# A change to a kernel

A Trainium2 kernel in raw Bass. Each change is traced through the code before it is run; then its result is given, and at the end why.

## The inputs

From the reference program:

~~~python
kernel_name = 'mk_gnn_ffn_d1_gnn_r8_b69f6c'
~~~

The reference program's inputs, by name, type and shape:

~~~text
x: float32 [6250, 256]
src: int32 [106250]
dst: int32 [106250]
edge_attr3_1x1: float32 [106250, 1, 1]
L0_gnn_W: float32 [256, 256]
L0_gnn_w_att_src: float32 [1, 4, 64]
L0_gnn_w_att_dst: float32 [1, 4, 64]
L0_ffn_Wr: float32 [256, 8]
L0_ffn_br: float32 [8]
L0_ffn_W1: float32 [8, 256, 256]
L0_ffn_b1: float32 [8, 256]
L0_ffn_g1: float32 [8, 256]
L0_ffn_be1: float32 [8, 256]
L0_ffn_m1: float32 [8, 256]
L0_ffn_v1: float32 [8, 256]
L0_ffn_W2: float32 [8, 256, 256]
L0_ffn_b2: float32 [8, 256]
L0_ffn_g2: float32 [8, 256]
L0_ffn_be2: float32 [8, 256]
L0_ffn_m2: float32 [8, 256]
L0_ffn_v2: float32 [8, 256]
L0_ffn_Wo: float32 [8, 256, 256]
L0_ffn_bo: float32 [8, 256]
~~~

## The kernel

This version passes the check below. Parts that the changes do not touch are left out, as marked.

~~~python
from contextlib import ExitStack
import concourse.bass as bass
from concourse import mybir
ALU = mybir.AluOpType
ACT = mybir.ActivationFunctionType
AX = mybir.AxisListType
F32 = mybir.dt.float32
I32 = mybir.dt.int32
U32 = mybir.dt.uint32
F32R = mybir.dt.float32r
BF16 = mybir.dt.bfloat16
P = 128
NT = 125
D = 256
KC = D // P
H = 4
# ... lines 17 to 19 left out
TE = 18
# ... lines 21 to 26 left out
BIG = 1e37
TINY = 1e-30
RING = 2
# ... lines 30 to 35 left out
MAXIMA_STEPS = 16
SUMS_STEPS = 16
GATE_STEPS = 3
class Pair:
    def __init__(self, k, off):
        self.k, self.off = k, off
    @property
    def n(self):
        return self.off if isinstance(self.k, int) else self.k * 2 + self.off
    @property
    def half(self):
        return self.off // 2 if isinstance(self.k, int) else self.k + self.off // 2
    @property
    def par(self):
        return self.off % 2
    def begins(self, d):
        return isinstance(self.k, int) and self.off < d
    def within(self, count):
        return not isinstance(self.k, int) or self.off < count
    def __add__(self, d):
        return Pair(self.k, self.off + d)
def over_pairs(eng, lo, hi, body, peel=0, tail=0):
    first, hi = lo, hi - tail
    for n in range(peel):
        if first < hi:
            body(Pair(0, first))
            first += 1
    turns = (hi - first) // 2
    if turns > 0:
        with eng.Fori(0, turns) as k:
            body(Pair(k, first))
            body(Pair(k, first + 1))
    for n in range(hi - (hi - first) % 2, hi + tail):
        body(Pair(0, n))
def over_stages(eng, pairs, body, tail=0):
    body(None, None, Pair(0, 0), (0, 0, 0))
    body(None, Pair(0, 0), None, (1, 0, 0))
    body(None, None, Pair(0, 1), (1, 1, 0))
    over_pairs(eng, 0, pairs - 2, lambda f: body(f, f + 1, f + 2, (f.n + 2, f.n + 1, f.n)), peel=1, tail=tail)
    body(Pair(0, pairs - 2), Pair(0, pairs - 1), None, (pairs, pairs - 1, pairs - 2))
    body(Pair(0, pairs - 1), None, None, (pairs, pairs, pairs - 1))
def before(f, s, steps):
    return (f, s - steps) if s >= steps else (f + -1, s - steps + EX)
class Chain:
    def __init__(self, eng, sem):
        self.eng, self.sem, self.base, self.count = eng, sem, 0, 0
    def start(self, base):
        self.base, self.count = base, 0
    def did(self, ins):
        ins.then_inc(self.sem, 1)
        self.count += 1
    def settle(self, alone=None):
        self.eng.wait_ge(self.sem, self.base + self.count)
        if alone is not None:
            self.eng.sem_inc(alone, 1)
def gnn_ffn_kernel(nc, x, src, dst, dist, W, att_src, att_dst, Wr, br, W1, b1, g1, be1, m1, v1, W2, b2, g2, be2,
# ... lines 92 to 94 left out
    TILES = N // NT
    NP = TILES // 2
    EB = E // NT
    assert NP * 2 * NT == N and EB * NT == E and TILES + 1 <= P and NP >= 4
    EPAD = (-(E + WIN)) % P
    PADDED = E + WIN + EPAD
    with ExitStack() as ctx:
        def sb(name, shape, dt=F32):
            return ctx.enter_context(nc.sbuf_tensor(name, shape, dt))
        def bank(name):
            return ctx.enter_context(nc.psum_tensor(name, [P, 512], F32))
        def sem(name):
            return ctx.enter_context(nc.semaphore(name))
# ... lines 108 to 111 left out
        ident = sb("ident", [P, P])
# ... lines 113 to 122 left out
        eps_ln = sb("eps_ln", [P, 1])
# ... lines 124 to 137 left out
        gath = sb("gath", [P, RING, 2, TE, ROW])
# ... lines 139 to 144 left out
        src_win = sb("src_win", [P, RING, 2, TE], U32)
        dst_win = sb("dst_win", [P, RING, 2, TE], I32)
        dist_win = sb("dist_win", [P, RING, 2, TE])
        x_res = sb("x_res", [P, RING, 2, D])
# ... lines 149 to 158 left out
        nval = sb("nval", [P, 2, TH])
        nmax = sb("nmax", [P, 2, H])
        zmax = sb("zmax", [P, 2, H])
        edm = sb("edm", [P, 2, 2 * H])
        edm_rest = sb("edm_rest", [P, 2, 2 * H])
        edm_parts = sb("edm_parts", [P, PARTS, 2, 2 * H], BF16)
        z = sb("z", [P, 2 * TE, H])
        lz = sb("lz", [P, 2 * TE, H])
        wgt = sb("wgt", [P, 2 * TE, H])
        rden = sb("rden", [P, 2, H])
        stats = sb("stats", [P, 2, 6])
# ... lines 170 to 175 stand in the diff
        rsub = sb("rsub", [P, 2, EX])
        rexp = sb("rexp", [P, 2, EX])
        rmax = sb("rmax", [P, 2])
        rsum = sb("rsum", [P, 2])
        rinv = sb("rinv", [P, 2])
        gate = sb("gate", [P, RING, 2, EX])
        gate_t = sb("gate_t", [EX, 2, NT])
        h1 = sb("h1", [P, KC, 2, NT])
        h2 = sb("h2", [P, KC, 2, NT])
        bankA, bankB, bankC = bank("bankA"), bank("bankB"), bank("bankC")
        bankE = [bank("bankE0"), bank("bankE1")]
        bankH1, bankH2, bankY = bank("bankH1"), bank("bankH2"), bank("bankY")
        attn_in, small_in, pads_src = sem("attn_in"), sem("small_in"), sem("pads_src")
        weights_in = sem("weights_in")
        consts = sem("consts")
        dve_step = sem("dve_step")
        act_step = sem("act_step")
        fills = sem("fills")
        wx_ready, bn_turned, bn_sum, bn_root, bn_ready = (
            sem("wx_ready"), sem("bn_turned"), sem("bn_sum"), sem("bn_root"), sem("bn_ready"))
        t_x = [sem("t_x0"), sem("t_x1")]
# ... lines 197 to 204 stand in the diff
        win_in = [sem("win_in0"), sem("win_in1")]
        x_in = [sem("x_in0"), sem("x_in1")]
        dst_row_in = sem("dst_row_in")
        rows_in = [sem("rows_in0"), sem("rows_in1")]
        esrc_kept = sem("esrc_kept")
        ends_ready, onehot_kept = sem("ends_ready"), sem("onehot_kept")
        rel_ready, turn_done, turn_kept, seg_done, back_done = (
            sem("rel_ready"), sem("turn_done"), sem("turn_kept"), sem("seg_done"), sem("back_done"))
        onehot_ready, onehotT_ready, nodes_done, edm_ready, edge_done = (
            sem("onehot_ready"), sem("onehotT_ready"), sem("nodes_done"), sem("edm_ready"), sem("edge_done"))
        logit_ready, ex_ready, msg_ready, hi_ready, lo_ready, agg_done = (
# ... lines 216 to 251 left out
        def general(eng, path):
            eng.wait_ge(p_ready, 1)
            flag = eng.value_load(plan_i[0:1, P:P + 1], min_val=0, max_val=2 * P)
            with eng.If(flag > 0):
                path()
        xin = x_res
        xnt = x1
        ft_rows = gath[:, 0, 0, 0:4, :].rearrange("p (r u) c -> p r u c", r=2)
        dst_all = gath[:, 1, 0, :, :].rearrange("p t c -> p (t c)")[:, 0:EB].bitcast(I32)
# ... lines 261 to 268 left out
        J = TILES + 1
# ... lines 270 to 273 left out
        first_dst = sb("first_dst", [P, J])
# ... lines 275 to 277 left out
        block = ctx.enter_context(nc.Block())
        PER_WIN = 16 * 6
        PER_ROWS = 16 * 2 * TE
        @block.sync
        def _(sp):
            sp.dma_start(wx[:, :, 0:D], W.rearrange("(c k) n -> k c n", k=P)).then_inc(attn_in, 16)
            sp.dma_start(att[:, 0, :], att_src.rearrange("a h c -> a (h c)").broadcast_to([P, D])).then_inc(attn_in, 16)
            sp.dma_start(att[:, 1, :], att_dst.rearrange("a h c -> a (h c)").broadcast_to([P, D])).then_inc(attn_in, 16)
            def load_x(g):
                if not g.begins(2):
                    sp.wait_ge(t_norm, g.n * 2 - 2)
# ... lines 289 to 294 stand in the diff
            sp.dma_start(dist_pad[0:E].rearrange("(a b) -> a b", a=NT),
# ... lines 296 to 302 stand in the diff
            sp.wait_ge(pads_src, 16 * 7)
            sp.dma_start(dst_prev[0:NT, :], dst_pad[0:E].rearrange("(a b) -> a b", a=NT)).then_inc(p_in, 16)
            over_pairs(sp, 2, NP, load_x)
            sp.wait_ge(t_stored[0], 16 * ((NP + 1) // 2))
            sp.wait_ge(t_stored[1], 16 * (NP // 2))
            sp.nop().then_inc(table_ready, 1)
            def path():
                sp.sem_inc(res_free, 1)
                with sp.Fori(0, TILES) as j:
                    sp.wait_ge(res_ready, j + 1)
                    sp.dma_start(table2[bass.ds(j * NT, NT), :], gp_res[0:NT, :]).then_inc(res_stored, 16)
# ... lines 314 to 332 left out
            def load_dst_row(g, c):
                if not g.begins(1) or c:
                    sp.wait_ge(onehotT_ready, g.n * 4 + c)
                    sp.sem_inc(passed, 1)
                first = sp.value_load(plan_i[0:1, bass.ds(g.n * 2 + c // 2, 1)], min_val=0, max_val=E)
                sp.dma_start(dst_row[:], dst_pad[bass.ds(first + 1 + (c % 2) * (WIN // 2), WIN // 2)].rearrange("(a t) -> a t", a=1).broadcast_to([P, WIN // 2])
                             ).then_inc(dst_row_in, 16)
            def store(f):
                sp.wait_ge(y_added, f.n * YS + YS)
                sp.sem_inc(passed, 1)
                sp.dma_start(out_pairs[f.n], x1[0:NT, f.par, :, :]).then_inc(out_stored[f.par], 16)
            load_windows(Pair(0, 0))
            load_dst_row(Pair(0, 0), 0)
            load_windows(Pair(0, 1))
            load_res(Pair(0, 0))
            load_res(Pair(0, 1))
            def body(f, g, a, done):
                reload = g is not None and (g + 2).within(NP)
                if reload:
                    sp.wait_ge(msg_ready, g.n * CHUNKS + 1)
                    sp.sem_inc(passed, 1)
                    load_windows(g + 2)
                if f is not None and not f.begins(1):
                    store(f + -1)
                if a is not None:
                    for c in range(1, 4):
                        load_dst_row(a, c)
                if reload:
                    sp.wait_ge(xn_ready, g.n * 2 + 2)
                    sp.sem_inc(passed, 1)
                    load_res(g + 2)
                if a is not None and (a + 1).within(NP):
                    load_dst_row(a + 1, 0)
            over_stages(sp, NP, body, tail=1)
            store(Pair(0, NP - 1))
            sp.wait_ge(out_stored[0], 16 * ((NP + 1) // 2))
            sp.wait_ge(out_stored[1], 16 * (NP // 2))
        @block.gpsimd
        def _(pool):
            pool.memset(ident[:], 1.0).then_inc(consts, 1)
# ... lines 373 to 375 left out
            pool.memset(eps_ln[:], LN_EPS).then_inc(consts, 1)
            pool.wait_ge(consts, 3)
            pool.affine_select(out=ident[:], in_=ident[:], compare_op=ALU.is_equal, fill=0.0, base=0,
# ... lines 379 to 384 left out
            pool.wait_ge(p_block, 1)
            pool.indirect_dma_start(blk[0:J, :], None, dst.rearrange("(a b) -> a b", a=NT),
                                    bass.IndirectOffsetOnAxis(blk_i[0:J, 0:1].bitcast(U32), 0)).then_inc(p_fetched, 16)
            def path():
                pool.wait_ge(table_ready, 1)
                pool.sem_inc(tile_go, 1)
                with pool.Fori(0, TILES) as j:
                    with pool.Fori(0, CH) as i:
                        pool.wait_ge(max_free, j * CH + i + 1)
                        pool.dma_start(gp_src[:], src_pad[bass.ds(i * P, P)].rearrange("(p a) -> p a", a=1).bitcast(U32)).then_inc(max_in, 16)
                        pool.dma_start(gp_dst_row, dst_pad[bass.ds(i * P + 1, P)].rearrange("(a e) -> a e", a=1).broadcast_to([P, P])).then_inc(max_in, 16)
# ... lines 396 to 400 left out
                    with pool.Fori(0, CH) as i:
# ... lines 402 to 405 left out
                        pool.dma_start(gp_dst_row, dst_pad[bass.ds(i * P + 1, P)].rearrange("(a e) -> a e", a=1).broadcast_to([P, P])).then_inc(sum_in, 16)
# ... lines 407 to 415 left out
            def gather(g):
                pool.wait_ge(win_in[g.par], (g.half + 1) * PER_WIN)
                pool.sem_inc(passed, 1)
                for u in range(2):
                    if not g.begins(2):
# ... lines 421 to 426 left out
            over_pairs(pool, 0, NP, gather, peel=2)
        @block.tensor
        def _(pe):
            pe.wait_ge(consts, 9)
            pe.wait_ge(small_in, 16 * 13)
            for l in range(2):
                mm = pe.transpose(bankC[:, l * 80:l * 80 + 80], bn_rows[0:80, l, :], ident[0:80, 0:80])
            mm.then_inc(bn_turned, 1)
            def turn_x(g):
                pe.wait_ge(t_norm, g.n * 2 + 2)
                if not g.begins(1):
                    pe.wait_ge(t_xT, g.n)
                for u in range(2):
                    for c in range(KC):
                        mm = pe.transpose(bankA[:, (u * KC + c) * NT:(u * KC + c + 1) * NT],
                                          xnt[0:NT, g.par, u, c * P:(c + 1) * P], ident[0:NT, 0:NT])
                mm.then_inc(t_turned, 1)
            def project(g):
                pe.wait_ge(t_xT, g.n + 1)
                if not g.begins(1):
                    pe.wait_ge(t_rows, g.n * 2)
                for u in range(2):
                    for c in range(KC):
                        mm = pe.matmul(bankE[u][0:NT, 0:ROWX], xT[:, g.par, c, u, :], wx[:, c, :],
                                       start=(c == 0), stop=(c == KC - 1))
# ... lines 452 to 463 stand in the diff
            pe.matmul(bankH2[0:1, P:P + 1], bad1[0:NT, :], ones[0:NT, 0:1], start=True, stop=True).then_inc(p_flag, 1)
            def turn_logits(g):
                pe.wait_ge(rel_ready, g.n + 1)
                pe.wait_ge(esrc_kept, g.n + 1)
                for u in range(2):
                    pe.transpose(bankA[0:TH, u * 2 * P:u * 2 * P + P], esrc[:, u, :], ident[:, :])
                    mm = pe.transpose(bankA[0:TH, u * 2 * P + P:(u + 1) * 2 * P],
                                      rel[:, u, :, :].rearrange("p t h -> p (t h)"), ident[:, :])
                mm.then_inc(turn_done, 1)
            def turn_back(g):
                pe.wait_ge(seg_done, g.n + 1)
                for u in range(2):
                    pe.transpose(bankB[:, (u * 2) * TH:(u * 2 + 1) * TH], scan_end[:, u, :], ident[0:TH, 0:TH])
                    mm = pe.transpose(bankB[:, (u * 2 + 1) * TH:(u * 2 + 2) * TH], change[:, u, 1:P + 1],
                                      ident[0:TH, 0:TH])
# ... lines 479 to 512 left out
            def turn_x1(g):
                pe.wait_ge(xn_ready, g.n * 2 + 2)
                for u in range(2):
                    for c in range(KC):
                        mm = pe.transpose(bankA[:, (c * 2 + u) * NT:(c * 2 + u + 1) * NT],
                                          xn[0:NT, u, c * P:(c + 1) * P], ident[0:NT, 0:NT])
# ... lines 519 to 527 left out
            def turn_gate(f):
                pe.wait_ge(gate_ready, f.n + 1)
                for u in range(2):
                    mm = pe.transpose(bankC[0:EX, u * NT:(u + 1) * NT], gate[0:NT, f.par, u, :], ident[0:NT, 0:NT])
                mm.then_inc(gateT_done, 1)
            def out_bias(f):
                pe.wait_ge(gateT_kept, f.n + 1)
                if not f.begins(1):
# ... lines 536 to 548 left out
            def layer1(f, e, between):
                if e or not f.begins(1):
# ... lines 551 to 553 left out
                layer(w1, e, lambda c: xT[:, f.par, c, :, :].rearrange("p u n -> p (u n)"), bankH1, between).then_inc(h1_done, 1)
            def layer2(f, e, between):
                pe.wait_ge(h1_kept, f.n * EX + e + 1)
                if e or not f.begins(1):
                    pe.wait_ge(h2_kept, f.n * EX + e)
                layer(w2, e, lambda c: h1[:, c, :, :].rearrange("p u n -> p (u n)"), bankH2, between).then_inc(h2_done, 1)
            def layer3(f, e, between):
                pe.wait_ge(h2_kept, f.n * EX + e + 1)
                pe.wait_ge(y_added, f.n * YS + e + 1)
                for u in range(2):
                    for c in range(KC):
                        mm = pe.matmul(bankY[0:NT, u * D:(u + 1) * D], h2[:, c, u, :], wo[:, e * KC + c, :],
                                       start=(c == 0), stop=(c == KC - 1))
                        if u * KC + c < 2 * KC - 1:
                            between()
                mm.then_inc(y_done, 1)
            def nothing():
                pass
            def body(f, g, a, done):
                for s in range(EX):
                    small = to_nodes(a) if a is not None and s == 7 else to_edges(g) if g is not None and s == 0 else iter(())
                    def between():
                        for _ in range(SMALL_RUN):
                            next(small, None)
                    if f is not None:
                        layer1(f, s, between if s == 7 else nothing)
                        if s == 0:
                            route(f)
                        if s == 1:
                            turn_gate(f)
                        if s == 2:
                            out_bias(f)
                    if a is not None:
                        if s == 2:
                            turn_logits(a)
                        if s == 4:
                            turn_back(a)
                    if f is not None and (s >= 1 or not f.begins(1)):
                        layer2(*before(f, s, 1), between)
                    if g is not None and s == 7:
                        turn_x1(g)
                    if f is not None and (s >= 2 or not f.begins(1)):
                        layer3(*before(f, s, 2), between)
                    for _ in small:
                        pass
                    if g is not None and 2 <= s < 2 + CHUNKS:
                        aggregate(g, s - 2)
            def path():
                with pe.Fori(0, TILES) as j:
                    pe.wait_ge(tile_go, j + 1)
                    pe.sem_inc(passed, 1)
                    with pe.Fori(0, CH) as i:
                        pe.wait_ge(max_rows, i * 16 + 16)
                        for h in range(H):
                            mm = pe.matmul(bankA[0:NT, h * P:(h + 1) * P], gp_rows[:, D + h:D + h + 1].broadcast_to([P, NT]),
                                           ident[:, :], start=True, stop=True)
# ... lines 610 to 617 left out
            over_stages(pe, NP, body)
            last = Pair(0, NP - 1)
            layer2(last, EX - 1, nothing)
            layer3(last, EX - 2, nothing)
            layer3(last, EX - 1, nothing)
        @block.scalar
        def _(act):
            act.dma_start(wr[:], Wr.rearrange("(c k) e -> k c e", k=P)).then_inc(small_in, 16)
            act.dma_start(br_row[:], br.rearrange("(a e) -> a e", a=1)).then_inc(small_in, 16)
            act.dma_start(bo_rows[:], bo).then_inc(small_in, 16)
            for l, params in enumerate(((b1, g1, be1, m1, v1), (b2, g2, be2, m2, v2))):
                for i, prm in enumerate(params):
                    act.dma_start(bn_rows[16 * i:16 * i + 16, l, :], prm.rearrange("e (c k) -> (e c) k", k=P)).then_inc(small_in, 16)
            for buf, dram in ((w1, W1), (w2, W2), (wo, Wo)):
                act.dma_start(buf[:], dram.rearrange("e (c k) n -> k (e c) n", k=P)).then_inc(weights_in, 16)
# ... lines 633 to 639 stand in the diff
                    act.wait_ge(t_ft, g.n * 2 - 2)
                act.activation(xT[:, g.par, :, :, :].rearrange("p c u n -> p u c n"),
                               bankA[:, 0:2 * KC * NT].rearrange("p (u c n) -> p u c n", u=2, c=KC),
                               ACT.Copy).then_inc(t_xT, 1)
            def keep_rows(g):
                act.wait_ge(t_ft, g.n * 2 + 2)
                if not g.begins(2):
                    act.wait_ge(t_stored[g.par], g.half * 16)
                for u in range(2):
                    act.activation(ft_rows[0:NT, g.par, u, :], bankE[u][0:NT, 0:ROW], ACT.Copy).then_inc(act_step, 1)
                    act.activation(edst[0:NT, bass.ds(g.n * 2 + u, 1), :].rearrange("p a h -> p (a h)"),
# ... lines 651 to 654 left out
            root(Pair(0, 0))
            root(Pair(0, 1))
            keep_xT(Pair(0, 0))
# ... lines 658 to 661 left out
            over_pairs(act, 2, NP, turn, peel=2)
            keep_xT(Pair(0, NP - 1))
            keep_rows(Pair(0, NP - 2))
            keep_rows(Pair(0, NP - 1))
            act.wait_ge(bn_sum, 1)
            act.activation(bn_cols[:, :, 4, :], bn_cols[:, :, 4, :], ACT.Sqrt).then_inc(bn_root, 1)
# ... lines 668 to 674 left out
            def keep_onehot(g, c):
                act.wait_ge(onehot_ready, g.n * 2 + c // 2 + 1)
                if c or not g.begins(1):
# ... lines 678 to 680 left out
            def keep_high(g, c):
                act.wait_ge(msg_ready, g.n * CHUNKS + c + 1)
                if c or not g.begins(1):
# ... lines 684 to 689 left out
            def root1(g, u):
                act.wait_ge(var_ready, g.n * 2 + u + 1)
                act.activation(std[0:NT, u:u + 1], mv[0:NT, u, 1:2], ACT.Sqrt, bias=eps_ln[0:NT, :]).then_inc(std_ready, 1)
# ... lines 693 to 701 left out
            def relu(f, e, l, done, target, source):
                act.wait_ge(done, f.n * EX + e + 1)
                kept = h1_kept if l == 0 else h2_kept
                for hc in range(KC):
                    ins = act.activation(target[:, hc, :, :].rearrange("p u n -> p (u n)"),
                                         source[:, hc * 2 * NT:(hc + 1) * 2 * NT], ACT.Relu,
                                         bias=bn_shift[:, l, e * KC + hc:e * KC + hc + 1],
                                         scale=bn_scale[:, l, e * KC + hc:e * KC + hc + 1])
                ins.then_inc(kept, 1)
            def relu1(f, e):
                if e or not f.begins(1):
                    act.wait_ge(h2_done, f.n * EX + e)
                relu(f, e, 0, h1_done, h1, bankH1)
            def relu2(f, e):
                if e or not f.begins(1):
                    act.wait_ge(y_done, f.n * YS + e + (1 if e else 0))
                relu(f, e, 1, h2_done, h2, bankH2)
            def body(f, g, a, done):
                for s in range(EX):
                    if g is not None and s == 6:
                        root1(g, 0)
                    if g is not None and s == 1:
                        exp_logits(g)
                    if f is not None:
                        if s == 0:
                            exp_route(f)
                        relu1(f, s)
                        if s == 1:
                            keep_gate(f)
                    if a is not None and s == 2:
                        keep_turned(a)
                    if g is not None and s == 7:
                        keep_x1T(g)
                    if f is not None and (s >= 1 or not f.begins(1)):
                        relu2(*before(f, s, 1))
                    if a is not None and s == 1:
                        keep_esrc(a)
                    if g is not None:
                        if 1 <= s < 1 + CHUNKS:
                            keep_high(g, s - 1)
                        if 2 <= s < 1 + CHUNKS:
                            keep_onehot(g, s - 1)
                        if s == 6:
                            root1(g, 1)
                    if a is not None and s == 7:
                        keep_onehot(a, 0)
# ... lines 748 to 754 left out
            over_stages(act, NP, body)
            relu2(Pair(0, NP - 1), EX - 1)
        @block.vector
        def _(dve):
# ... lines 759 to 763 left out
            own.did(dve.tensor_copy(bound[:], bound_i[:]))
            own.did(dve.memset(change[:], 1.0))
            dve.wait_ge(attn_in, 48)
            for c in range(KC):
                for k in range(2):
                    own.did(dve.tensor_tensor(att_prod, wx[:, c, 0:D], att[:, k, :], ALU.mult))
                    own.settle()
                    ins = dve.tensor_reduce(wx[:, c, D + k * H:D + (k + 1) * H],
                                            att_prod.rearrange("p (h c) -> p h c", h=H), AX.X, ALU.add)
                    if c == KC - 1 and k == 1:
                        ins.then_inc(wx_ready, 1)
# ... lines 775 to 804 stand in the diff
            own.settle()
            own.did(dve.tensor_scalar(blkf[0:J, :], coarse[0:J, :], -1.0, 0.0, ALU.add, ALU.max))
# ... lines 807 to 818 stand in the diff
            own.did(dve.tensor_reduce(bad1[0:NT, :], scr2[0:NT, :], AX.X, ALU.max))
            own.settle()
            dve.nop().then_inc(p_row, 1)
            dve.wait_ge(bn_turned, 1)
            own.did(dve.tensor_copy(bn_cols[:].rearrange("p l k c -> p (l k c)"), bankC[:, 0:2 * 5 * EX * KC]))
            own.settle()
            dve.tensor_scalar(bn_cols[:, :, 4, :], bn_cols[:, :, 4, :], BN_EPS, None, ALU.add).then_inc(bn_sum, 1)
            dve.wait_ge(p_flag, 1)
            own.did(dve.tensor_copy(plan_f[:, 0:J], bankH2[0:1, 0:J]))
            own.did(dve.tensor_copy(plan_f[:, P:P + 1], bankH2[0:1, P:P + 1]))
            own.settle()
            own.did(dve.tensor_tensor(plan_f[:, 2 * P:2 * P + TILES], plan_f[:, 1:J], plan_f[:, 0:TILES], ALU.subtract))
# ... lines 831 to 838 left out
            own.did(dve.tensor_copy(plan_i[:, 0:J], plan_f[:, 0:J]))
            own.did(dve.tensor_copy(plan_i[:, P:P + 1], plan_f[:, P:P + 1]))
            own.settle()
            dve.nop().then_inc(p_ready, 1)
            dve.wait_ge(bn_root, 1)
            own.did(dve.reciprocal(bn_cols[:, :, 4, :], bn_cols[:, :, 4, :]))
            own.did(dve.tensor_tensor(bn_shift[:], bn_cols[:, :, 0, :], bn_cols[:, :, 3, :], ALU.subtract))
            own.settle()
            own.did(dve.tensor_tensor(bn_scale[:], bn_cols[:, :, 1, :], bn_cols[:, :, 4, :], ALU.mult))
            own.settle()
            own.did(dve.tensor_tensor(bn_shift[:], bn_shift[:], bn_scale[:], ALU.mult))
# ... lines 850 to 853 left out
            def path():
# ... lines 855 to 857 left out
                with dve.Fori(0, TILES) as j:
# ... lines 859 to 865 left out
                    with dve.Fori(0, CH) as i:
                        mine.start(tile_base + i * MAX_STEPS + 1)
                        dve.wait_ge(max_in, i * 32 + 32)
                        mine.did(dve.tensor_scalar(gp_away[0:NT], gp_dst_row[0:NT], here, -BIG, ALU.not_equal, ALU.mult))
                        dve.wait_ge(max_spread, j * CH + i + 1)
                        mine.settle()
                        mine.did(dve.tensor_tensor(gp_val[0:NT], bankA[0:NT, 0:H * P].rearrange("n (h e) -> n h e", h=H),
                                                   gp_away[0:NT].unsqueeze(1).broadcast_to([NT, H, P]), ALU.add))
# ... lines 874 to 883 left out
                    mine.did(dve.scalar_tensor_tensor(gp_edm[0:NT, H:2 * H], gp_zmax[0:NT], SLOPE, gp_zmax[0:NT], ALU.mult, ALU.max))
                    mine.settle(alone=passed)
                    with dve.Fori(0, CH) as i:
                        mine.start(tile_base + CH * MAX_STEPS + 3 + i * SUM_STEPS)
                        dve.wait_ge(sum_in, i * 64 + 64)
                        mine.did(dve.tensor_scalar(gp_rel[:], gp_dst[:], base[:, bass.ds(j, 1)], None, ALU.subtract))
# ... lines 890 to 896 left out
                        mine.did(dve.scalar_tensor_tensor(gp_l, gp_z, SLOPE, gp_z, ALU.mult, ALU.max))
                        mine.settle()
                        mine.did(dve.tensor_tensor(gp_l, gp_l, bankB[:, H:2 * H], ALU.subtract))
# ... lines 900 to 902 left out
                        mine.did(dve.tensor_scalar(gp_w, gp_rows[:, D:ROW], gp_dist[:], None, ALU.mult))
                        mine.settle()
                        rows = gp_rows[:, 0:D].rearrange("e (h c) -> e h c", h=H)
                        dve.tensor_tensor(rows, rows, gp_w.unsqueeze(2).broadcast_to([P, H, DH]), ALU.mult).then_inc(sum_msg, 1)
# ... lines 907 to 912 left out
                    mine.did(dve.reciprocal(gp_den[0:NT], gp_den[0:NT]))
# ... lines 914 to 916 left out
                    dve.tensor_tensor(gp_res[0:NT, 0:D].rearrange("n (h c) -> n h c", h=H),
                                      gp_acc[0:NT, 0:D].rearrange("n (h c) -> n h c", h=H),
                                      gp_den[0:NT].unsqueeze(2).broadcast_to([NT, H, DH]), ALU.mult).then_inc(res_ready, 1)
# ... lines 920 to 922 left out
            def shift_dst(g):
                dve.wait_ge(win_in[g.par], (g.half + 1) * PER_WIN)
                for u in range(2):
                    ins = dve.tensor_scalar(rel[:, u, :, :], dst_win[:, g.par, u, :].unsqueeze(2).broadcast_to([P, TE, H]),
                                            base[:, bass.ds(g.n * 2 + u, 1)], None,
                                            ALU.subtract)
                ins.then_inc(rel_ready, 1)
            def segments(g):
# ... lines 931 to 933 left out
                own.did(dve.tensor_scalar(reset[:], change[:, :, 0:P], -BIG, None, ALU.mult))
                own.settle()
                for u in range(2):
                    ins = dve.tensor_tensor_scan(scan[:, u, :], reset[:, u, :], turned[:, u, 0, :], -BIG, ALU.add, ALU.max)
                own.did(ins)
                own.settle()
                dve.tensor_tensor(scan_end[:], scan[:], change[:, :, 1:P + 1], ALU.mult).then_inc(seg_done, 1)
            def in_parts(whole, rest, parts, done):
                own.did(dve.tensor_copy(parts[0], whole))
                own.settle()
                own.did(dve.tensor_tensor(rest, whole, parts[0], ALU.subtract))
# ... lines 945 to 947 left out
                dve.tensor_tensor(parts[2], rest, parts[1], ALU.subtract).then_inc(done, 1)
# ... lines 949 to 953 left out
            def make_onehot(g, u):
                dve.wait_ge(rel_ready, g.n + 1)
                if not g.begins(1):
                    dve.wait_ge(onehot_kept, g.n * CHUNKS - 2 + 2 * u)
                dve.tensor_tensor(onehot_b[:, u, :, :], iota[:].unsqueeze(1).broadcast_to([P, TE, NT]),
                                  rel[:, u, :, 0:1].broadcast_to([P, TE, NT]), ALU.is_equal).then_inc(onehot_ready, 1)
# ... lines 960 to 964 left out
            def node_maxima(g):
# ... lines 966 to 968 left out
                own.did(dve.tensor_scalar(nmask[0:NT], cols[:, :, PARTS * H:NCOL], -1.0, BIG, ALU.add, ALU.mult))
                own.settle()
                own.did(dve.tensor_tensor(flat, cols[:, :, 2 * H:3 * H], nmask[0:NT].broadcast_to([NT, 2 * TE, H]), ALU.add))
# ... lines 972 to 981 left out
                own.did(dve.scalar_tensor_tensor(edm[0:NT, :, H:2 * H], zmax[0:NT], SLOPE, zmax[0:NT], ALU.mult, ALU.max))
                own.settle()
                in_parts(edm[0:NT], edm_rest[0:NT], [edm_parts[0:NT, i] for i in range(PARTS)], edm_ready)
            def logits(g):
# ... lines 986 to 990 left out
                own.did(dve.scalar_tensor_tensor(lz[:], z[:], SLOPE, z[:], ALU.mult, ALU.max))
                own.settle()
                own.did(dve.tensor_tensor(lz[:], lz[:], cols[:, :, 1, :], ALU.subtract))
                own.settle()
                dve.tensor_scalar(lz[:], lz[:], 0.0, None, ALU.min).then_inc(logit_ready, 1)
            def weigh(g):
                dve.wait_ge(ex_ready, g.n + 1)
                own.did(dve.tensor_tensor(wgt[:], gath[:, g.par, :, :, D:ROW].rearrange("p u t h -> p (u t) h"),
                                          dist_win[:, g.par, :, :].rearrange("p u t -> p (u t)").unsqueeze(2).broadcast_to([P, 2 * TE, H]), ALU.mult))
                own.settle()
            def messages(g, c):
                u, cols = c // 2, (c % 2) * TC
                rows = gath[:, g.par, u, cols:cols + TC, 0:D].rearrange("p t (h c) -> p t h c", h=H)
                dve.tensor_tensor(rows, rows, wgt[:, u * TE + cols:u * TE + cols + TC, :].unsqueeze(3).broadcast_to([P, TC, H, DH]),
                                  ALU.mult).then_inc(msg_ready, 1)
            def low_part(g, c):
                dve.wait_ge(hi_ready, g.n * CHUNKS + c + 1)
                whole = gath[:, g.par, c // 2, (c % 2) * TC:(c % 2 + 1) * TC, :]
                dve.tensor_tensor(msg_lo[:], whole, msg_hi[:].bitcast(F32), ALU.subtract).then_inc(lo_ready, 1)
            def residual(g, u):
# ... lines 1011 to 1014 left out
                own.did(dve.reciprocal(rden[0:NT, u, :], rden[0:NT, u, :]))
                own.settle()
                if not g.begins(2):
                    dve.wait_ge(out_stored[g.par], g.half * 16)
                own.did(dve.tensor_tensor(x1[0:NT, g.par, u, :].rearrange("n (h c) -> n h c", h=H),
                                          bankE[u][0:NT, 0:D].rearrange("n (h c) -> n h c", h=H),
                                          rden[0:NT, u, :].unsqueeze(2).broadcast_to([NT, H, DH]), ALU.mult))
# ... lines 1022 to 1024 left out
                own.did(dve.bn_stats(stats[0:NT, u, :], x1[0:NT, g.par, u, :]))
                own.settle(alone=passed)
                dve.bn_aggr(mv[0:NT, u, :], stats[0:NT, u, :]).then_inc(var_ready, 1)
            def norm1(g, u):
                dve.wait_ge(std_ready, g.n * 2 + u + 1)
                own.did(dve.reciprocal(rstd[0:NT, u:u + 1], std[0:NT, u:u + 1]))
                own.settle()
                dve.tensor_scalar(xn[0:NT, u, :], x1[0:NT, g.par, u, :], mv[0:NT, u, 0:1], rstd[0:NT, u:u + 1],
                                  ALU.subtract, ALU.mult).then_inc(xn_ready, 1)
            def gates(f):
# ... lines 1035 to 1038 left out
                dve.tensor_tensor(rsub[0:NT], r, rmax[0:NT, :].unsqueeze(2).broadcast_to([NT, 2, EX]), ALU.subtract
# ... lines 1040 to 1043 left out
                own.did(dve.reciprocal(rinv[0:NT, :], rsum[0:NT, :]))
                own.settle()
                dve.tensor_tensor(gate[0:NT, f.par], rexp[0:NT], rinv[0:NT, :].unsqueeze(2).broadcast_to([NT, 2, EX]), ALU.mult
                                  ).then_inc(gate_ready, 1)
            def add_y(f, k):
                dve.wait_ge(y_done, f.n * YS + k + 1)
                if k:
                    dve.wait_ge(y_added, f.n * YS + k)
                acc = x1[0:NT, f.par, :, :]
                if k == 0:
                    dve.wait_ge(gate_ready, f.n + 1)
                    dve.tensor_tensor(acc.rearrange("n u c -> n (u c)"), bankY[0:NT, :], acc.rearrange("n u c -> n (u c)"),
                                      ALU.add).then_inc(y_added, 1)
                    return
                for u in range(2):
                    ins = dve.scalar_tensor_tensor(acc[:, u, :], bankY[0:NT, u * D:(u + 1) * D], gate[0:NT, f.par, u, k - 1:k],
                                                   acc[:, u, :], ALU.mult, ALU.add)
                ins.then_inc(y_added, 1)
            setup_steps = own.base + own.count
            def body(f, g, a, done):
                own.start(setup_steps + done[0] * MAXIMA_STEPS + done[1] * SUMS_STEPS + done[2] * GATE_STEPS)
                for s in range(EX):
                    if a is not None and s == 0:
                        shift_dst(a)
                    if f is not None and s == 0:
                        gates(f)
                    if g is not None:
                        if s == 1:
                            logits(g)
                            weigh(g)
                        if 1 <= s < 1 + CHUNKS:
                            messages(g, s - 1)
                    if f is not None and s == 2:
                        add_y(f, 0)
                    if g is not None and s == 5:
                        residual(g, 0)
                    if a is not None and s == 5:
                        split_maxima(a)
                    if g is not None and 2 <= s < 2 + CHUNKS:
                        low_part(g, s - 2)
                    if a is not None:
                        if s == 3:
                            segments(a)
                        if s in (3, 4):
                            make_onehot_t(a, s - 3)
                        if s in (5, 6):
                            make_onehot(a, s - 5)
                        if s == 6:
                            make_onehot_t(a, 2)
                    if g is not None:
                        if s == 6:
                            residual(g, 1)
                            norm1(g, 0)
                        if s == 7:
                            norm1(g, 1)
                    if a is not None and s == 7:
                        make_onehot_t(a, 3)
                        node_maxima(a)
                    if f is not None and (s >= 2 or not f.begins(1)):
                        pair, expert = before(f, s, 2)
                        add_y(pair, expert + 1)
                assert own.count == (MAXIMA_STEPS * (a is not None) + SUMS_STEPS * (g is not None)
                                     + GATE_STEPS * (f is not None)), own.count
            over_stages(dve, NP, body)
            add_y(Pair(0, NP - 1), EX - 1)
            add_y(Pair(0, NP - 1), EX)
INS = ["x", "src", "dst", "edge_attr3_1x1", "L0_gnn_W", "L0_gnn_w_att_src", "L0_gnn_w_att_dst", "L0_ffn_Wr", "L0_ffn_br",
# ... lines 1111 to 1125 left out
~~~

## The check

Each version is built for the chip and then run in the instruction-level simulator with its race detector on. The run must end, and the outputs must be finite and agree with the reference within bounds. A version can fail by a data race, a semaphore race, a deadlock, NaN or inf, wrong values, a read of memory that it has not written, or a refusal by the build. The simulator fills memory that was never written with NaN and refuses most reads of bytes that still belong to an earlier tile.

## Change 1, to the kernel above

~~~diff
--- before.py
+++ after.py
@@ -170,6 +170,8 @@
         mv = sb("mv", [P, 2, 2])
         std = sb("std", [P, 2])
         rstd = sb("rstd", [P, 2])
+        t_mv = sb("t_mv", [P, RING, 2, 2])
+        t_root = sb("t_root", [P, RING, 2])
         xn = sb("xn", [P, 2, D])
         x1 = sb("x1", [P, RING, 2, D])
         xT = sb("xT", [P, RING, KC, 2, NT])
@@ -197,8 +199,8 @@
         t_var, t_std, t_norm, t_turned, t_xT, t_ft, t_rows = (
             sem("t_var"), sem("t_std"), sem("t_norm"), sem("t_turned"), sem("t_xT"), sem("t_ft"), sem("t_rows"))
         t_stored = [sem("t_stored0"), sem("t_stored1")]
-        p_in, p_first, p_coarse, p_block, p_fetched, p_row, p_flag, p_ready = (
-            sem("p_in"), sem("p_first"), sem("p_coarse"), sem("p_block"), sem("p_fetched"), sem("p_row"),
+        p_all, p_in, p_first, p_coarse, p_block, p_fetched, p_row, p_flag, p_ready = (
+            sem("p_all"), sem("p_in"), sem("p_first"), sem("p_coarse"), sem("p_block"), sem("p_fetched"), sem("p_row"),
             sem("p_flag"), sem("p_ready"))
         setup_done = sem("setup_done")
         passed = sem("passed")
@@ -289,6 +291,7 @@
                 sp.dma_start(xin[0:NT, g.par, :, :], x_pairs[g.n]).then_inc(t_x[g.par], 16)
             load_x(Pair(0, 0))
             load_x(Pair(0, 1))
+            sp.dma_start(dst_all[0:NT, :], dst.rearrange("(a b) -> a b", a=NT)).then_inc(p_all, 16)
             sp.wait_ge(fills, 1)
             sp.dma_start(dst_pad[1:1 + E].rearrange("(a b) -> a b", a=NT), dst.rearrange("(a b) -> a b", a=NT)).then_inc(pads_src, 16)
             sp.dma_start(src_pad[0:E].rearrange("(a b) -> a b", a=NT), src.rearrange("(a b) -> a b", a=NT)).then_inc(pads_src, 16)
@@ -296,7 +299,6 @@
                          dist.rearrange("(a b) c d -> a (b c d)", a=NT)).then_inc(pads_src, 16)
             sp.dma_start(src_pad[E:E + WIN].rearrange("(a b) -> a b", a=P), pad_fill[:, 0:TE]).then_inc(pads_src, 16)
             sp.dma_start(dist_pad[E:E + WIN].rearrange("(a b) -> a b", a=P).bitcast(I32), pad_fill[:, 0:TE]).then_inc(pads_src, 16)
-            sp.dma_start(dst_all[0:NT, :], dst.rearrange("(a b) -> a b", a=NT)).then_inc(p_in, 16)
             sp.wait_ge(fills, 2)
             sp.dma_start(dst_pad[1 + E:1 + E + WIN].rearrange("(a b) -> a b", a=P), neg_fill[:, 0:TE]).then_inc(pads_src, 16)
             sp.dma_start(dst_pad[0:1].rearrange("(a b) -> a b", a=1), neg_fill[0:1, 0:1]).then_inc(pads_src, 16)
@@ -452,12 +454,13 @@
                     mm.then_inc(t_ft, 1)
             pe.wait_ge(wx_ready, 1)
             turn_x(Pair(0, 0))
-            pe.wait_ge(p_first, 1)
-            pe.matmul(bankH1[0:J, 0:NT], first_dst[0:NT, :], ident[0:NT, 0:NT], start=True, stop=True).then_inc(p_coarse, 1)
             def table_turn(g):
                 turn_x(g)
                 project(g + -1)
-            over_pairs(pe, 1, NP, table_turn, peel=1)
+            table_turn(Pair(0, 1))
+            pe.wait_ge(p_first, 1)
+            pe.matmul(bankH1[0:J, 0:NT], first_dst[0:NT, :], ident[0:NT, 0:NT], start=True, stop=True).then_inc(p_coarse, 1)
+            over_pairs(pe, 2, NP, table_turn)
             project(Pair(0, NP - 1))
             pe.wait_ge(p_row, 1)
             pe.matmul(bankH2[0:1, 0:J], startf[0:J, :], ident[0:J, 0:J], start=True, stop=True)
@@ -633,7 +636,7 @@
             act.wait_ge(consts, 3)
             def root(g):
                 act.wait_ge(t_var, g.n + 1)
-                act.activation(std[0:NT, :], mv[0:NT, :, 1], ACT.Sqrt, bias=eps_ln[0:NT, :]).then_inc(t_std, 1)
+                act.activation(t_root[0:NT, g.par, :], t_mv[0:NT, g.par, :, 1], ACT.Sqrt, bias=eps_ln[0:NT, :]).then_inc(t_std, 1)
             def keep_xT(g):
                 act.wait_ge(t_turned, g.n + 1)
                 if not g.begins(2):
@@ -775,30 +778,35 @@
                     else:
                         own.did(ins)
                         own.settle()
-            dve.wait_ge(p_in, 32)
-            dve.tensor_copy(first_dst[0:NT, :], dst_all[0:NT, 0:1].broadcast_to([NT, J])).then_inc(p_first, 1)
             fixed = own.count
-            def norm(g):
-                own.start(fixed + g.n * 2)
+            def moments(g):
                 dve.wait_ge(t_x[g.par], (g.half + 1) * 16)
                 for u in range(2):
                     ins = dve.bn_stats(stats[0:NT, u, :], xin[0:NT, g.par, u, :])
                 own.did(ins)
                 own.settle(alone=passed)
                 for u in range(2):
-                    ins = dve.bn_aggr(mv[0:NT, u, :], stats[0:NT, u, :])
+                    ins = dve.bn_aggr(t_mv[0:NT, g.par, u, :], stats[0:NT, u, :])
                 ins.then_inc(t_var, 1)
+            def norm(g):
                 dve.wait_ge(t_std, g.n + 1)
-                own.did(dve.reciprocal(rstd[0:NT, :], std[0:NT, :]))
+                own.did(dve.reciprocal(t_root[0:NT, g.par, :], t_root[0:NT, g.par, :]))
                 own.settle()
                 if not g.begins(2):
                     dve.wait_ge(t_turned, g.n - 1)
                 for u in range(2):
-                    dve.tensor_scalar(xnt[0:NT, g.par, u, :], xin[0:NT, g.par, u, :], mv[0:NT, u, 0:1],
-                                      rstd[0:NT, u:u + 1], ALU.subtract, ALU.mult).then_inc(t_norm, 1)
-            norm(Pair(0, 0))
-            norm(Pair(0, 1))
-            own.start(fixed + 4)
+                    dve.tensor_scalar(xnt[0:NT, g.par, u, :], xin[0:NT, g.par, u, :], t_mv[0:NT, g.par, u, 0:1],
+                                      t_root[0:NT, g.par, u:u + 1], ALU.subtract, ALU.mult).then_inc(t_norm, 1)
+            def normalise(g):
+                own.start(fixed + g.n * 2 - 1)
+                moments(g)
+                norm(g + -1)
+            own.start(fixed)
+            moments(Pair(0, 0))
+            normalise(Pair(0, 1))
+            dve.wait_ge(p_all, 16)
+            dve.tensor_copy(first_dst[0:NT, :], dst_all[0:NT, 0:1].broadcast_to([NT, J])).then_inc(p_first, 1)
+            own.start(fixed + 3)
             dve.wait_ge(p_coarse, 1)
             own.did(dve.tensor_scalar(scr[0:J, 0:NT], bankH1[0:J, 0:NT], bound[0:J, :], None, ALU.is_lt, ALU.add,
                                       accum_out=coarse[0:J, :]))
@@ -807,12 +815,15 @@
             own.settle()
             dve.tensor_copy(blk_i[0:J, :], blkf[0:J, :]).then_inc(p_block, 1)
             fixed += own.count
-            over_pairs(dve, 2, NP, norm)
+            over_pairs(dve, 2, NP, normalise)
+            own.start(fixed + 2 * NP - 1)
+            norm(Pair(0, NP - 1))
             own.start(fixed + 2 * NP)
             dve.wait_ge(p_fetched, 16)
             own.did(dve.tensor_scalar(scr[0:J, :], blk[0:J, :], bound[0:J, :], None, ALU.is_lt))
             own.settle()
             own.did(dve.tensor_reduce(fine[0:J, :], scr[0:J, :], AX.X, ALU.add))
+            dve.wait_ge(p_in, 16)
             own.did(dve.tensor_tensor(scr2[0:NT, :], dst_prev[0:NT, :], dst_all[0:NT, :], ALU.is_gt))
             own.settle()
             own.did(dve.scalar_tensor_tensor(startf[0:J, :], blkf[0:J, :], float(EB), fine[0:J, :], ALU.mult, ALU.add))
~~~

### Trace

1. The hunks, in order.
- SBUF: adds `t_mv` [P, RING, 2, 2] (32 bytes per partition) and `t_root` [P, RING, 2] (16 bytes).
- Semaphores: adds `p_all`.
- SP: the `dst_all` load moves ahead of `sp.wait_ge(fills, 1)` and increments `p_all` instead of `p_in`; the old line goes.
- PE: the `bankH1` matmul that increments `p_coarse` moves from after `turn_x(Pair(0, 0))` to after `table_turn(Pair(0, 1))`; the loop starts at 2 with no peel.
- ACT: `root` reads `t_mv[.., g.par, ..]` and writes `t_root[.., g.par, ..]`.
- DVE: `norm` splits into `moments` and `norm`, and `normalise(g)` runs `moments(g)` then `norm(g + -1)`. The `first_dst` copy follows `normalise(Pair(0, 1))`, and a last `norm(Pair(0, NP - 1))` follows the loop. The wait on `p_in` becomes 16 and moves before the `scr2` compare.

2. Space and operands. The two tensors hold 48 bytes per partition together, and there is one more semaphore, so the growth is small and likely fits. `t_root` is SBUF fp32, `reciprocal` runs in place on DVE, and the scalars `t_mv[.., 0:1]` and `t_root[.., u:u + 1]` are [NT, 1] fp32 of one dtype. All start at partition 0. Legal.

3. The SP load. Does `dst_all` (a view of `gath[:, 1, 0]`) have its data before each read? DVE does `dve.wait_ge(p_all, 16)` before the `first_dst` copy, and the later `scr2` compare is after that on the same engine. `dst_prev` is the only printed DMA left on `p_in`, 16, and `dve.wait_ge(p_in, 16)` precedes its read. `pads_src` keeps its seven increments, because the moved DMA never counted there.

4. The DVE chain counts. Let F be `fixed`. `own.start(fixed)` and `moments(0)` bring `dve_step` to F+1. `normalise(1)` starts at F + 1*2 - 1 = F+1; `moments(1)` gives F+2, and `norm(0)`'s reciprocal gives F+3. `own.start(fixed + 3)` agrees. With c coarse steps, `fixed` becomes F' = F+c and the semaphore is F'+3; `normalise(2)` starts at F'+3, which agrees. Each `normalise` adds 2, so `normalise(NP-1)` ends at F'+2NP-1, and the last `norm` takes it to F'+2NP, which is the following `own.start`. The counts hold.

5. Pair arithmetic. In the loop `g + -1` is Pair(k, 1) or Pair(k, 2). For Pair(k, 1) at k=0: n=1, par=1, half=0. `begins(2)` is false for a register pair, so `dve.wait_ge(t_turned, g.n - 1)` waits for 0 there and is met at once; pair 1 is the first user of `xnt` slot 1, so no wait was needed. At k=1, n=3 waits for `t_turned` 2, that is, pair 1 turned. Right.

6. `root` and the new slots. ACT waits `t_var` >= g.n + 1, and `bn_aggr` for both u precedes that increment, the increment being on the second. `norm(g)` waits `t_std` >= g.n + 1 before the reciprocal of `t_root`. Slot g.par is rewritten by `root(2)` only after `t_var` 3, which DVE issues in `moments(2)`, behind the reads of `norm(0)`. Every byte is written before its first read.

7. `stats` is single. In `normalise(1)` `bn_stats` overwrites `stats` that `bn_aggr` of pair 0 reads, with only `dve.wait_ge(t_x[g.par], ...)` between. Formerly the `t_std` wait stood there and implied that `bn_aggr` had finished. Is this write-after-read ordered? Both are on the VectorE queue; the Trainium skill (VectorE page) describes the queue as strict FIFO, and its DRAIN as holding the next operation's start until the pipe is empty, while warning only about a stale read-after-write. Here the earlier instruction reads and the later writes, so stale data is not expected; whether the race detector would object cannot be settled from the lines. It stays a minor risk.

8. The moved PE matmul. What must happen before `p_coarse` is incremented? PE order is now `turn_x(Pair(0, 0))`, `table_turn(Pair(0, 1))`, `pe.wait_ge(p_first, 1)`, then the matmul with `.then_inc(p_coarse, 1)`. `table_turn(Pair(0, 1))` begins with `turn_x(Pair(0, 1))`, whose first line is `pe.wait_ge(t_norm, g.n * 2 + 2)`, so `t_norm` >= 4.

Who increments `t_norm`? In the printed lines only the `tensor_scalar` in `norm`, once per u, so 2 per pair. The value 4 needs `norm(0)` and `norm(1)`.

DVE order: `moments(Pair(0, 0))`; `normalise(Pair(0, 1))`, which is `moments(1)` then `norm(0)`, leaving `t_norm` at 2; then `dve.wait_ge(p_all, 16)`, the `first_dst` copy (`p_first` = 1), `own.start(fixed + 3)`, and `dve.wait_ge(p_coarse, 1)`. `norm(1)` is reached only through `normalise` of pair 2, inside `over_pairs(dve, 2, NP, normalise)`, after that wait.

So DVE waits for `p_coarse` from PE, and PE waits for `t_norm` 4 from DVE with the matmul behind the wait. Each engine's stream is taken in program order, so neither can skip ahead.

9. Could anything else break the cycle? Before the change the matmul came behind `turn_x(0)` alone, which needs `t_norm` 2, and DVE had run `norm(0)` and `norm(1)`. The delay of `norm` by one pair removes `norm(1)` from the part before the `p_coarse` wait, while the matmul moved one pair later. ACT cannot help: `root(1)` brings `t_std` to 2, but nobody runs `norm(1)`. SP proceeds to `load_x(Pair)` for pair 2, since `t_norm` 2 is met, then stalls at pair 3. The omitted PE lines 452 on belong to `project`, after the stuck wait.

10. Remaining places, briefly. `project(0)` in `table_turn(1)` also sits behind the wait, so `t_ft` never rises. The `scr2` wait on `p_in` is never reached.

11. Weighing. The cycle between `dve.wait_ge(p_coarse, 1)` and `pe.wait_ge(t_norm, 4)` does not depend on timing or data and is met on every schedule. The `stats` reuse is only a possible complaint, though it would come earlier if raised. The forecast is a hang in the setup phase, with PE and DVE waiting on each other.

Verdict before the run: it deadlocks (chance of passing: 3 in 100).

### Result

The version failed with a data race.

~~~text
RaceCondition: Single-core race (core 0)
WRITE(stats) without proper synchronization with prior op READ(stats) which is DVE instruction #16, but this WRITE is only synchronized with DVE instructions through #15.
Prior Instruction I-4891 : DVE BNStatsAggregate out=[dt.float32@t_mv_set:[[8, 125], [1, 2]]] in=[dt.float32@stats_set:[[12, 125], [1, 6]]] 
Current Instruction I-4894 : DVE BNStats wait:S[t_x1]>=16 out=[dt.float32@stats_set:[[12, 125], [1, 6]]] in=[dt.float32@x_res_set+512:[[1024, 125], [1, 256]]] 
~~~

## Trying a fix

Step 7 located it, but as a minor risk: READ(stats) #16 is pair 0's first `bn_aggr`, I-4894 pair 1's `bn_stats`, synchronized only through #15. `moments` must await `t_var` before rewriting `stats`. Step 8's hidden deadlock needs the matmul ahead of `table_turn(Pair(0, 1))`.

~~~diff
--- before.py
+++ after.py
@@ -458,7 +458,7 @@
                 turn_x(g)
                 project(g + -1)
-            table_turn(Pair(0, 1))
             pe.wait_ge(p_first, 1)
             pe.matmul(bankH1[0:J, 0:NT], first_dst[0:NT, :], ident[0:NT, 0:NT], start=True, stop=True).then_inc(p_coarse, 1)
+            table_turn(Pair(0, 1))
             over_pairs(pe, 2, NP, table_turn)
             project(Pair(0, NP - 1))
@@ -781,4 +781,6 @@
             fixed = own.count
             def moments(g):
+                if not g.begins(1):
+                    dve.wait_ge(t_var, g.n)
                 dve.wait_ge(t_x[g.par], (g.half + 1) * 16)
                 for u in range(2):
~~~

The second `bn_aggr` of each pair raises `t_var`, so waiting for `g.n` covers both reads of `stats` by every earlier pair. The matmul now needs only `t_norm` 2, which `norm(0)` supplies before DVE waits for `p_coarse`. No `dve_step` count or space total changes. The zero-valued `t_turned` wait for pair 1 and the left-out lines of ACT's `turn` remain small risks, so a pass is likely. Chance of passing: 86 in 100.

The patched version passed the check.

The run confirms that the patched version passes the check; it was not run on a chip. The `t_var` wait cures the race with a real completion wait and gives up the overlap of pair 1's `bn_stats` with pair 0's `bn_aggr`. The matmul's later place is given up too; no run tested either hunk alone. The forecast's "needs only `t_norm` 2" is false: `pe.wait_ge(p_first, 1)` also precedes it.

## Why change 1 failed

The deciding rule is the race message's: a DVE write needs a wait or an explicit drain that covers completion of DVE's earlier read of the same bytes, and program order on DVE is not enough for it. `own.settle(alone=passed)` covers the `bn_stats` before it, not the `bn_aggr` after it. Before the change `dve.wait_ge(t_std, g.n + 1)` stood between one pair's `bn_aggr` and the next pair's `bn_stats`, and ACT increments `t_std` only after waiting for `t_var`.

Chip harm is unclear. The Trainium skill's VectorE page measures stale reads after writes, and says that an instruction which is not held may start before the pipe is empty. No run here shows what a chip does with this write after a read.

The `p_coarse` cycle was a second fault by the code. No run showed it.

The trace in hindsight. Step 7 found the right pair but left it as "a minor risk". It used the DRAIN as "holding the next operation's start until the pipe is empty", although the same passage of the skill says that an instruction which is not held starts earlier. The step misnames its source for the strict FIFO queue, which the PSUM and TensorE pages state. The code pointed the other way: the setup loop settles after a `tensor_reduce` that reads `att_prod`, before its next turn rewrites `att_prod`. Step 11 then ranked the deadlock first, although step 7's access is met earlier.

Step 6 names only the rewrite of `t_root` by `root(2)`. `moments(2)` also rewrites slot 0 of `t_mv`, on DVE itself, and completion waits order that after the reads of `norm(0)`: `load_x(2)` waits for `t_norm` >= 2, and `moments(2)` waits for that load.

Step 9's remark on PE lines 452 on is wrong: they stand in the diff, and most of them are setup code outside `project`. The cycle of steps 8 and 9 holds by the code: PE needs `t_norm` 4, while DVE stops at `p_coarse` with 2.

To carry over. When a software-pipelining change moves one pair's work ahead of another's, list each buffer slot that is used again (here `stats`) and find the completion wait that orders its rewrite after its last read. A wait on another engine that the change moves may have been that order, and program order on DVE does not satisfy this checker.
